# Moving the attention loop's working buffers `L_t` from two slots in `stage` to four slots in `tmp`

A Trainium2 kernel in raw Bass, reviewed for correctness before it was run.

## The reference

~~~python
import numpy as np
import jax
import jax.numpy as jnp
def _softmax(x, axis=-1):
    return jax.nn.softmax(x, axis=axis)
def _gelu(x):
    return jax.nn.gelu(x, approximate=True)
def _silu(x):
    return jax.nn.silu(x)
def _sigmoid(x):
    return jax.nn.sigmoid(x)
def _layernorm(x, axis=-1, eps=1e-05):
    m = jnp.mean(x, axis=axis, keepdims=True)
    v = jnp.var(x, axis=axis, keepdims=True)
    return (x - m) / jnp.sqrt(v + eps)
def _scatter_add(tgt, idx, src, axis=0):
    return tgt.at[idx].add(src)
def _segment_sum(src, seg, n):
    return jax.ops.segment_sum(src, seg, n)
kernel_name = 'mk_adj_resnorm_d1_adj_r2_5f6a17'
def setup_inputs(seed: int=0):
    np.random.seed(seed)
    _w = jnp.asarray
    def _rec_inputs():
        import jax
        import jax.numpy as jnp
        _gk = jax.random.key(seed)
        x = -9.806e-05 + 1 * jax.random.normal(jax.random.fold_in(_gk, 1), (2048, 128), jnp.float32)
        _a = jax.random.bernoulli(jax.random.fold_in(_gk, 2), 0.00195312, (2048, 2048))
        _a = jnp.logical_or(_a, jnp.swapaxes(_a, -1, -2))
        _a = jnp.logical_or(_a, jnp.eye(2048, dtype=bool))
        _af = _a.astype(jnp.float32)
        _af = _af * jax.random.uniform(jax.random.fold_in(_gk, 3), (2048, 2048), jnp.float32, 0.05, 1)
        adj = _af
        return (x, adj)
    x, adj = _rec_inputs()
    def _L0_gnn_setup():
        import jax, jax.numpy as jnp
        import numpy as np
        N_NODE = 2048
        N_FEA_IN = 128
        N_FEA_OUT = 128
        key = jax.random.key(seed)
        k_x, k_a, k_w, k_att = jax.random.split(key, 4)
        stdv_w = 1.0 / np.sqrt(N_FEA_OUT)
        stdv_a = 1.0 / np.sqrt(2 * N_FEA_OUT)
        X = jax.random.normal(k_x, (N_NODE, N_FEA_IN), dtype=jnp.float32)
        A = jax.random.uniform(k_a, (N_NODE, N_NODE), dtype=jnp.float32)
        W = jax.random.uniform(k_w, (N_FEA_IN, N_FEA_OUT), minval=-stdv_w, maxval=stdv_w, dtype=jnp.float32)
        a = jax.random.uniform(k_att, (1, 2 * N_FEA_OUT), minval=-stdv_a, maxval=stdv_a, dtype=jnp.float32)
        return {'X': X, 'A': A, 'W': W, 'a': a}
    _L0_gnn_all = _L0_gnn_setup()
    _L0_gnn_in = {k: v for k, v in _L0_gnn_all.items() if k in ('W', 'a')}
    del _L0_gnn_all
    return {'x': x, 'adj': adj, 'L0_gnn_W': _L0_gnn_in['W'], 'L0_gnn_a': _L0_gnn_in['a']}
def reference(x, adj, L0_gnn_W, L0_gnn_a):
    import jax
    import jax.numpy as jnp
    def _L0_gnn_ref(X, A, W, a):
        import jax, jax.numpy as jnp
        import numpy as np
        N_NODE = 2048
        N_FEA_IN = 128
        N_FEA_OUT = 128
        XW = jnp.matmul(X, W)
        f = W.shape[1]
        s_col = jnp.matmul(XW, a[0, :f])
        s_row = jnp.matmul(XW, a[0, f:])
        Z1 = jax.nn.leaky_relu(s_row[:, None] + s_col[None, :], negative_slope=0.01)
        den = jnp.exp(Z1)
        num = jnp.matmul(A, den)
        att = jnp.where(num != 0, den / jnp.where(num != 0, num, 1.0), 0.0)
        H = jnp.matmul(A, jnp.matmul(att, XW))
        return H
    x = _layernorm(x + _L0_gnn_ref(x, adj, L0_gnn_W, L0_gnn_a), axis=-1)
    return x
_drawn_inputs = setup_inputs
def setup_inputs(seed=0):
    import zlib
    import numpy as np
    out = dict(_drawn_inputs(seed))
    spreads = {}
    factors = {}
    for name, (base, spread) in spreads.items():
        noise = np.random.default_rng([zlib.crc32(name.encode()), seed]).standard_normal(out[name].shape)
        drawn = base * np.exp(spread * noise) if base else spread * noise
        out[name] = jnp.asarray(drawn.astype(out[name].dtype))
    for name, factor in factors.items():
        out[name] = (out[name] * factor).astype(out[name].dtype)
    return out
~~~

## The kernel before

This version passed the check below.

~~~python
import concourse.bass as bass
from concourse import mybir
from contextlib import ExitStack
import numpy as np
P = 128
W = 512
FEAT = 128
SLOPE = 0.01
EPS = 1e-5
TINY = 1e-18
NODES = 2048
NB = NODES // P
NS = 2 * NB - 1
BATCH = tuple((s, min(s + NB // 2, NS)) for s in range(0, NS, NB // 2))
STAIR = NB + 4
LOS = 4
R = 96
DSCALE = 8 * float(np.log(2.0))
def constants():
    q = np.arange(P)
    b = (q % 32) // NB
    cols = [np.where(b == 0, 1.0, SLOPE), np.where(b == 0, q % NB, -(q % NB)), 1.0 - b, -1.0 * b]
    rows = np.concatenate([np.arange(NB) + NB - 1.0, np.arange(NS) * 1.0])
    cst = np.concatenate([np.stack(cols, 1), np.broadcast_to(rows, (P, rows.size))], 1).astype(np.float32)
    before = (q[:, None] < q[None, :]).astype(np.float32)
    ids = np.stack(np.broadcast_arrays(np.arange(NB)[None, :], q[:, None]), 2).astype(np.float32)
    return cst, before, ids
def graph_attention_layernorm(nc, xT, x, adjT, w, wT, a2, cst, before, ids, out):
    F32 = mybir.dt.float32
    F16 = mybir.dt.float16
    BF16 = mybir.dt.bfloat16
    I32 = mybir.dt.int32
    U32 = mybir.dt.uint32
    ALU = mybir.AluOpType
    ACT = mybir.ActivationFunctionType
    AX = mybir.AxisListType
    N = NODES
    NC = N // W
    NP2 = NB // 2
    H = N // 2
    NG = 3
    ctx = ExitStack()
    with ctx:
        def sb(name, shape, dt=F32):
            return ctx.enter_context(nc.sbuf_tensor(name, shape, dt))
        def sem(name):
            return ctx.enter_context(nc.semaphore(name))
        def dram(name, shape, dt=F32):
            return nc.dram_tensor(name, shape, dt, kind="Internal").ap()
        Ahi = sb("Ahi", [P, NB, N], F16)
        Alo = sb("Alo", [P, NB, N], F16)
        stage = sb("stage", [P, NG * H])
        rrow = sb("rrow", [P, N])
        crow = sb("crow", [P, N])
        D = sb("D", [P, 2, NS, P], F16)
        xws = sb("xws", [P, N])
        tmp = sb("tmp", [P, N])
        wgt = sb("wgt", [P, N], F16)
        sums = sb("sums", [P, N], F16)
        E = sb("E", [P, 2, NB, R], F16)
        rcol = sb("rcol", [P, NB])
        ccol = sb("ccol", [P, NB])
        rs = sb("rs", [P, NB])
        cs = sb("cs", [P, NB])
        rank = sb("rank", [P, 2, NB])
        ranku = sb("ranku", [P, NB], U32)
        rest = sb("rest", [P, NB])
        perm = sb("perm", [P, 2, 3, NB], U32)
        onesb = sb("onesb", [P, 1], BF16)
        rslot = sb("rslot", [P, NS])
        cstt = sb("cstt", [P, 4 + NB + NS])
        ident = sb("ident", [P, P])
        a2s = sb("a2s", [P, 2])
        xwp = sb("xwp", [P, 2, FEAT])
        ends = sb("ends", [P, 2, NB])
        sc = sb("sc", [P, 8])
        t16 = sb("t16", [P, 4, NB])
        eexp = sb("eexp", [P, 2, NB])
        steps = sb("steps", [P, 2, NS])
        lohi = sb("lohi", [P, 2, NB], I32)
        jk = sb("jk", [P, NS], I32)
        mask = sb("mask", [P, NB])
        epst = sb("epst", [P, 2])
        stats = sb("stats", [P, NB, 6])
        mv = sb("mv", [P, NB, 2])
        rstd = sb("rstd", [P, NB])
        cj = sb("cj", [P, 2])
        z16 = sb("z16", [P, P], F16)
        xTs = tmp
        wTs = stage[:, N:N + FEAT]
        ws = stage[:, N + FEAT:N + 2 * FEAT]
        wa = stage[:, N + 2 * FEAT:N + 4 * FEAT].rearrange("p (i q) -> p i q", i=2)
        vals = xws[:, 0:5 * NB].bitcast(BF16).rearrange("p (i b v) -> p i b v", i=2, v=5)
        sorted5 = xws[:, 128:128 + 10 * NB].rearrange("p (i b v) -> p i b v", i=2, v=5)
        tie = xws[:, 384:384 + 3 * P // 2].bitcast(BF16).rearrange("p (i q) -> p i q", i=3)
        tri = xws[:, 640:640 + P]
        idt = xws[:, 768:768 + 2 * NB].rearrange("p (b v) -> p b v", v=2)
        flags = [D[:, :, :, :].rearrange("p a s j -> p (a s j)")[:, i * N:(i + 1) * N].bitcast(BF16) for i in range(3)]
        ramp16 = wgt
        st = [stage[:, g * H:(g + 1) * H] for g in range(NG)]
        q_t = [crow[:, 0:W], crow[:, W:2 * W]]
        lz_t = [crow[:, 2 * W:3 * W], crow[:, 3 * W:4 * W]]
        L_t = [stage[:, 0:W], stage[:, W:2 * W]]
        att = [stage[:, (2 + i) * W:(3 + i) * W] for i in range(4)]
        BT = rrow
        Bn = crow
        Bs = xws
        B16 = D[:, :, 0:NB, :]
        HT = rrow
        xs = stage[:, 0:N]
        y = crow[:, :].rearrange("p (b f) -> p b f", b=NB)
        d_xw = dram("d_xw", [N, FEAT])
        d_rs = dram("d_rs", [P, NB])
        d_b = dram("d_b", [N, FEAT])
        ps = ctx.enter_context(nc.psum_tensor("ps", [P, 8, W], F32))
        num = [ps[:, c, :] for c in range(NC)]
        bt = [ps[:, NC + c, :] for c in range(NC)]
        names = """in_w in_x in_c p_wa wa_sb p_row p_col r_even r_odd row_c rcol_sb ccol_sb p_xw xw_sb xw_out const
            ramp vals0 vals1 flags flags_used tied ranked ranked_sb placed found perm_r perm_c rs_out
            ends_in crow_t crow_sb slots_ready mask_ready
            g0 g1 g2 hi_done lo_dve lo_pool e_zero e_ready p_sums sums_hi sums_sb m_ready e_exp v jk_ready d_z d_lz d_exp d_hi d_lo
            w_exp w_m w_hi w_lo xws_in
            cj_ready num_ready q_ready lz_ready sq_done ln_done sub_done exp_done att_ready bt_added xwp_ready
            bt_sb b_t b_sb b_out b_in0 b_in1 bhi_done blo_done ht ht_sb h_t x_in var std y_ready stored""".split()
        S = {n: sem(n) for n in names}
        block = ctx.enter_context(nc.Block())
        def wait_lo(engine, n):
            engine.wait_ge(S["lo_dve"], n + 1 - (n + 1) // LOS)
            if n + 1 >= LOS:
                engine.wait_ge(S["lo_pool"], (n + 1) // LOS)
        def batch(i):
            s0, s1 = BATCH[i]
            o = (i % 2) * (N // 2)
            return (tmp[:, o:o + (s1 - s0) * P], [D[:, d, s0:s1, :].rearrange("p s j -> p (s j)") for d in range(2)], s1)
        def c_steps(n):
            if n < NB // 2:
                return range(2 * n, 2 * n + 2)
            n -= 1
            return range(2 * n, 2 * n + 2) if NB // 2 <= n < NB else range(0)
        @block.sync
        def _(sp):
            sp.dma_start(wTs[:, :], wT).then_inc(S["in_w"], 16)
            sp.dma_start(a2s[:, :], a2).then_inc(S["in_w"], 16)
            sp.dma_start(xTs[:, :], xT).then_inc(S["in_x"], 16)
            sp.dma_start(ws[:, :], w).then_inc(S["in_x"], 16)
            sp.dma_start(tri[:, :], before).then_inc(S["in_c"], 16)
            sp.dma_start(idt[:, :, :], ids).then_inc(S["in_c"], 16)
            sp.dma_start(cstt[:, :], cst).then_inc(S["in_c"], 16)
            sp.wait_ge(S["xw_sb"], 1)
            sp.dma_start(d_xw.rearrange("(b p) f -> p b f", p=P), stage[:, 0:N].rearrange("p (b f) -> p b f", b=NB)
                         ).then_inc(S["xw_out"], 16)
            sp.wait_ge(S["perm_r"], 1)
            sp.dma_start(d_rs, rs[:, :]).then_inc(S["rs_out"], 16)
            sp.wait_ge(S["rs_out"], 16)
            sp.dma_start(ends[:, 0, :], d_rs[0:1, :].to_broadcast([P, NB])).then_inc(S["ends_in"], 16)
            sp.dma_start(ends[:, 1, :], d_rs[P - 1:P, :].to_broadcast([P, NB])).then_inc(S["ends_in"], 16)
            sp.wait_ge(S["bt_added"], NB * NC)
            sp.dma_start(xs.rearrange("p (b f) -> p b f", b=NB), x.rearrange("(b p) f -> p b f", p=P)).then_inc(S["x_in"], 16)
            sp.wait_ge(S["b_out"], 16 * NB)
            for g in range(2):
                sp.dma_start(Bs[:, g * N // 2:(g + 1) * N // 2].rearrange("p (b f) -> p b f", b=NB // 2),
                             d_b.rearrange("(b p) f -> p b f", p=P)[:, g * NB // 2:(g + 1) * NB // 2, :]).then_inc(S[f"b_in{g}"], 16)
            for c in range(NC):
                sp.wait_ge(S["y_ready"], c + 1)
                sp.dma_start(out.rearrange("(b p) f -> p b f", p=P)[:, 4 * c:4 * c + 4, :],
                             y[:, 4 * c:4 * c + 4, :]).then_inc(S["stored"], 16)
            sp.wait_ge(S["stored"], 16 * NC)
        @block.gpsimd
        def _(pool):
            nc.gpsimd.memset(ident[:, :], 1.0).then_inc(S["const"], 1)
            nc.gpsimd.memset(epst[:, 0:1], EPS).then_inc(S["const"], 1)
            nc.gpsimd.memset(epst[:, 1:2], TINY).then_inc(S["const"], 1)
            nc.gpsimd.memset(E[:, :, :, :], 0.0).then_inc(S["e_zero"], 1)
            pool.wait_ge(S["const"], 3)
            nc.gpsimd.affine_select(out=ident[:, :], in_=ident[:, :], compare_op=ALU.is_equal, fill=0.0, base=0,
                                    pattern=[[-1, P]], channel_multiplier=1).then_inc(S["const"], 1)
            nc.gpsimd.iota(ramp16[:, :], pattern=[[1, N]], base=0, channel_multiplier=0,
                           allow_small_or_imprecise_dtypes=True).then_inc(S["ramp"], 1)
            nc.gpsimd.memset(onesb[:, :], 1.0).then_inc(S["const"], 1)
            pool.wait_ge(S["perm_r"], 1)
            pool.wait_ge(S["xw_out"], 16)
            rows = adjT.rearrange("k (h i) -> (k h) i", h=2)
            def fetch(n):
                b, h = divmod(n, 2)
                if n >= NG:
                    wait_lo(pool, n - NG)
                nc.gpsimd.indirect_dma_start(
                    out=st[n % NG], out_offset=None, in_=rows,
                    in_offset=bass.IndirectOffsetOnAxis(ap=perm[:, 0, h, b:b + 1], axis=0)).then_inc(S[f"g{n % NG}"], 16)
            for n in range(NG):
                fetch(n)
            for n in range(2 * NB):
                b, h = divmod(n, 2)
                if n % LOS == LOS - 1:
                    pool.wait_ge(S["hi_done"], n + 1)
                    nc.gpsimd.tensor_tensor(Alo[:, b, h * H:(h + 1) * H], st[n % NG], Ahi[:, b, h * H:(h + 1) * H],
                                            ALU.subtract).then_inc(S["lo_pool"], 1)
                if n + NG < 2 * NB:
                    fetch(n + NG)
                if n == STAIR + 1:
                    pool.wait_ge(S["mask_ready"], 1)
                    pool.wait_ge(S["w_exp"], 1)
                    w3 = tmp[0:R, :].rearrange("p (b j) -> p b j", b=NB)
                    nc.gpsimd.tensor_tensor(w3, w3, mask[0:R, :].unsqueeze(2).to_broadcast([R, NB, P]), ALU.mult
                                            ).then_inc(S["w_m"], 1)
                if n == NB + 2:
                    pool.wait_ge(S["perm_c"], 1)
                if NB + 2 <= n < NB + 2 + NB // 2:
                    for b in range(2 * (n - NB - 2), 2 * (n - NB - 1)):
                        nc.gpsimd.indirect_dma_start(
                            out=xws[:, b * FEAT:(b + 1) * FEAT], out_offset=None, in_=d_xw,
                            in_offset=bass.IndirectOffsetOnAxis(ap=perm[:, 1, 2, b:b + 1], axis=0)).then_inc(S["xws_in"], 16)
            pool.wait_ge(S["d_z"], NS)
            def pair(J0, first):
                for u in range(2):
                    for c in range(NC):
                        t = (J0 + u) * NC + c
                        if c == 0:
                            if not first:
                                pool.wait_ge(S["q_ready"], t - NC)
                            nc.gpsimd.tensor_copy(cj[:, u:u + 1], cs[:, bass.ds(J0 + u, 1)]).then_inc(S["cj_ready"], 1)
                            pool.wait_ge(S["cj_ready"], J0 + u + 1)
                        if not (first and u == 0 and c < 2):
                            pool.wait_ge(S["lz_ready"], t - 1)
                        nc.gpsimd.tensor_tensor(q_t[c % 2], rrow[:, c * W:(c + 1) * W],
                                                cj[:, u:u + 1].to_broadcast([P, W]), ALU.add).then_inc(S["q_ready"], 1)
            pair(0, True)
            with pool.Fori(1, NP2) as p:
                pair(2 * p, False)
            for b in range(NB):
                if b % 4 == 0:
                    pool.wait_ge(S["b_sb"], b // 4 + 1)
                nc.gpsimd.indirect_dma_start(
                    out=d_b, out_offset=bass.IndirectOffsetOnAxis(ap=ranku[:, b:b + 1], axis=0),
                    in_=Bn[:, b * FEAT:(b + 1) * FEAT], in_offset=None).then_inc(S["b_out"], 16)
        def transpose_back(pe, c):
            pe.wait_ge(S["ht_sb"], c + 1)
            for b in range(4 * c, 4 * c + 4):
                mm = nc.tensor.transpose(num[c][:, (b % 4) * P:(b % 4 + 1) * P], HT[:, b * P:(b + 1) * P], ident[:, :])
            mm.then_inc(S["h_t"], 1)
        @block.tensor
        def _(pe):
            pe.wait_ge(S["in_w"], 32)
            nc.tensor.matmul(bt[0][:, 0:2], wTs[:, :], a2s[:, :], start=True, stop=True).then_inc(S["p_wa"], 1)
            pe.wait_ge(S["in_x"], 32)
            pe.wait_ge(S["wa_sb"], 1)
            pe.wait_ge(S["const"], 4)
            for i in (1, 0):
                if i == 0:
                    pe.wait_ge(S["r_even"], 2)
                    pe.wait_ge(S["r_odd"], 2)
                for c in range(NC):
                    nc.tensor.matmul(num[c], wa[:, i, :], xTs[:, c * W:(c + 1) * W], start=True, stop=True).then_inc(S["p_row"], 1)
                if i == 0:
                    pe.wait_ge(S["row_c"], 1)
                for b in range(NB):
                    if i and b % 4 == 0:
                        h, c = divmod(b // 4, 2)
                        pe.wait_ge(S["r_odd"] if c else S["r_even"], h + 1)
                    mm = nc.tensor.transpose(bt[2 + i][:, 32 * b:32 * b + 32], (rrow if i else crow)[0:32, b * P:(b + 1) * P],
                                             ident[0:32, 0:32])
                mm.then_inc(S["p_col"], 1)
            for b in range(NB):
                mm = nc.tensor.matmul(num[b // 4][:, (b % 4) * P:(b % 4 + 1) * P], xTs[:, b * P:(b + 1) * P], ws[:, :],
                                      start=True, stop=True)
            mm.then_inc(S["p_xw"], 1)
            def sort_step(i, step):
                f = i * 2 * NB + step
                fl = flags[f % 3]
                b = step % NB
                if i and b == 0:
                    pe.wait_ge(S["ranked_sb"] if step < NB else S["placed"], 1)
                pe.wait_ge(S["flags"], f + 1)
                for kb in range(NB):
                    if step < NB:
                        mm = nc.tensor.matmul(bt[0][:, kb:kb + 1], fl[:, kb * P:(kb + 1) * P], onesb[:, :],
                                              start=(b == 0 and kb == 0), stop=(b == NB - 1), skip_group_check=True)
                    else:
                        mm = nc.tensor.matmul(bt[1][:, 5 * kb:5 * kb + 5], fl[:, kb * P:(kb + 1) * P], vals[:, i, b, :],
                                              start=(b == 0 and kb == 0), stop=(b == NB - 1), skip_group_check=True)
                if step < NB:
                    mm = nc.tensor.matmul(bt[0][:, b:b + 1], tie[:, f % 3, :], onesb[:, :], start=False, stop=(b == NB - 1),
                                          skip_group_check=True)
                mm.then_inc(S["flags_used"], 1)
            pe.wait_ge(S["const"], 5)
            for step in range(2 * NB):
                sort_step(0, step)
            pe.wait_ge(S["xw_sb"], 1)
            for n in range(2 * NB):
                for step in c_steps(n):
                    sort_step(1, step)
                if n == NB + 2:
                    pe.wait_ge(S["perm_c"], 1)
                    for b in range(NB):
                        mm = nc.tensor.matmul(bt[b // 4][:, (b % 4) * P:(b % 4 + 1) * P], cs[:, b:b + 1].to_broadcast([P, P]),
                                              ident[:, :], start=True, stop=True)
                    mm.then_inc(S["crow_t"], 1)
                if n == 0:
                    pe.wait_ge(S["e_ready"], 2)
                b, h = divmod(n, 2)
                wait_lo(pe, n)
                for c in (2 * h, 2 * h + 1):
                    for i, (e, a) in enumerate(((0, Ahi), (0, Alo), (1, Ahi))):
                        mm = nc.tensor.matmul(ps[0:R, c, :], E[:, e, b, :], a[:, b, c * W:(c + 1) * W],
                                              start=(b == 0 and i == 0), stop=(b == NB - 1 and i == 2))
                if b == NB - 1:
                    mm.then_inc(S["p_sums"], 1)
            def add_bt(J, u, c, first, last):
                t = J * NC + c
                if c == 0:
                    pe.wait_ge(S["xwp_ready"], J + 1)
                pe.wait_ge(S["att_ready"], t + 1)
                nc.tensor.matmul(bt[c], xwp[:, u, :], att[c], start=first, stop=last).then_inc(S["bt_added"], 1)
            pe.wait_ge(S["w_lo"], 1)
            pe.wait_ge(S["d_lo"], len(BATCH))
            LAG = 3
            def ends_of(J):
                return (pe.value_load(lohi[0:1, 0, bass.ds(J, 1)], min_val=0, max_val=NB - 1),
                        pe.value_load(lohi[0:1, 1, bass.ds(J, 1)], min_val=1, max_val=NB))
            def pair(J0, first, last):
                for u in range(2):
                    J = J0 + u
                    if u == 0:
                        lo, hi1 = ends_of(J)
                    else:
                        lo, hi1 = lo_next, hi1_next
                    for c in range(NC):
                        if u == 0 and c == NC - 1:
                            lo_next, hi1_next = ends_of(J + 1)
                        t = J * NC + c
                        if first and u == 0:
                            pe.wait_ge(S["sums_sb"], c + 1)
                        else:
                            pe.wait_ge(S["att_ready"], t - NC + 1)
                        nc.tensor.matmul(num[c], wgt[0:R, bass.ds(J * P, P)], sums[0:R, c * W:(c + 1) * W],
                                         start=True, stop=False, skip_group_check=True)
                        with pe.Fori(lo, hi1) as k:
                            slot = J + (NB - 1) - k
                            for i, (d, a) in enumerate(((0, Ahi), (0, Alo), (1, Ahi))):
                                nc.tensor.matmul(num[c], D[:, d, bass.ds(slot, 1), :], a[:, bass.ds(k, 1), c * W:(c + 1) * W],
                                                 start=False, stop=(i == 2), skip_group_check=True)
                        nc.tensor.matmul(num[c][:, 0:1], z16[:, :], z16[:, 0:1], start=False, stop=True,
                                         skip_group_check=True).then_inc(S["num_ready"], 1)
                        if not (first and u == 0 and c < LAG):
                            pu, pc = divmod(u * NC + c - LAG, NC)
                            add_bt(J0 + pu, pu % 2, pc, first and pu == 0, last and pu == 1)
            pair(0, True, False)
            with pe.Fori(1, NP2 - 1) as p:
                pair(2 * p, False, False)
            pair(NB - 2, False, True)
            def transpose_b(c):
                pe.wait_ge(S["bt_sb"], c + 1)
                for b in range(4 * c, 4 * c + 4):
                    mm = nc.tensor.transpose(num[c][:, (b % 4) * P:(b % 4 + 1) * P], BT[:, b * P:(b + 1) * P], ident[:, :])
                mm.then_inc(S["b_t"], 1)
            for c in range(NC - LAG, NC):
                add_bt(NB - 1, 1, c, False, True)
                transpose_b(c - 1)
            transpose_b(NC - 1)
            for c in range(NC):
                for k in range(NB):
                    if c == 0 and k % (NB // 2) == 0:
                        pe.wait_ge(S["blo_done"], k // (NB // 2) + 1)
                    for i, (d, a) in enumerate(((0, Ahi), (0, Alo), (1, Ahi))):
                        mm = nc.tensor.matmul(bt[c], B16[:, d, k, :], a[:, k, c * W:(c + 1) * W],
                                              start=(k == 0 and i == 0), stop=(k == NB - 1 and i == 2))
                mm.then_inc(S["ht"], 1)
                if c:
                    transpose_back(pe, c - 1)
            transpose_back(pe, NC - 1)
        @block.scalar
        def _(act):
            nc.scalar.preload_act_table_set("natural_log_exp_and_others")
            for c in (0, 2):
                act.wait_ge(S["p_row"], c + 1)
                nc.scalar.copy(rrow[:, c * W:(c + 1) * W], num[c]).then_inc(S["r_even"], 1)
            act.wait_ge(S["p_row"], 2 * NC)
            nc.scalar.copy(crow[:, :], ps[:, 0:4, :].rearrange("p c w -> p (c w)")).then_inc(S["row_c"], 1)
            act.wait_ge(S["p_xw"], 1)
            nc.scalar.copy(stage[:, 0:N], ps[:, 0:4, :].rearrange("p c w -> p (c w)")).then_inc(S["xw_sb"], 1)
            act.wait_ge(S["m_ready"], 1)
            nc.scalar.activation(eexp[:, 0, :], rs[:, :], ACT.Exp, bias=sc[:, 0:1]).then_inc(S["e_exp"], 1)
            nc.scalar.activation(eexp[:, 1, :], rs[:, :], ACT.Exp, bias=sc[:, 1:2], scale=SLOPE).then_inc(S["e_exp"], 1)
            for n in range(2 * NB):
                b, h = divmod(n, 2)
                act.wait_ge(S[f"g{n % NG}"], 16 * (n // NG + 1))
                nc.scalar.copy(Ahi[:, b, h * H:(h + 1) * H], st[n % NG]).then_inc(S["hi_done"], 1)
                if n == NB + 2:
                    act.wait_ge(S["crow_t"], 1)
                    nc.scalar.copy(crow[:, :], ps[:, 4:8, :].rearrange("p c w -> p (c w)")).then_inc(S["crow_sb"], 1)
                if n == STAIR + 1:
                    act.wait_ge(S["slots_ready"], 1)
                    nc.scalar.activation(tmp[0:R, :], crow[0:R, :], ACT.Exp, bias=sc[0:R, 6:7], scale=cstt[0:R, 0:1]
                                         ).then_inc(S["w_exp"], 1)
                    jc = nc.values_load_multi_w_load_instructions(
                        jk[0:1, :], engines=[mybir.EngineType.Activation], min_val=0, max_val=(NB - 1) * P,
                        skip_runtime_bounds_check_because="a multiple of 128 below N")[1]
                if n == STAIR + 2:
                    act.wait_ge(S["w_m"], 1)
                    nc.scalar.copy(wgt[0:R, :], tmp[0:R, :]).then_inc(S["w_hi"], 1)
                for i in range(len(BATCH)):
                    z, _, s1 = batch(i)
                    if n == STAIR + 3 + 2 * i:
                        if i == 0:
                            act.wait_ge(S["w_lo"], 1)
                        if i >= 2:
                            act.wait_ge(S["d_lo"], i - 1)
                        for s in range(BATCH[i][0], s1):
                            o = (s - BATCH[i][0]) * P
                            nc.scalar.activation(z[:, o:o + P], crow[:, bass.ds(jc[s], P)], ACT.Identity, bias=rslot[:, s:s + 1]
                                                 ).then_inc(S["d_z"], 1)
                    if n == STAIR + 4 + 2 * i:
                        act.wait_ge(S["d_lz"], i + 1)
                        nc.scalar.activation(z, z, ACT.Exp, bias=sc[:, 5:6]).then_inc(S["d_exp"], 1)
            for c in range(NC):
                act.wait_ge(S["p_sums"], c // 2 + 1)
                nc.scalar.copy(sums[0:R, c * W:(c + 1) * W], ps[0:R, c, :]).then_inc(S["sums_hi"], 1)
            act.wait_ge(S["xws_in"], 16 * NB)
            def exp_of(t, c):
                act.wait_ge(S["sub_done"], t + 1)
                nc.scalar.activation(L_t[c % 2], L_t[c % 2], ACT.Exp, bias=sc[:, 4:5]).then_inc(S["exp_done"], 1)
            def pair(J0, first):
                for u in range(2):
                    J = J0 + u
                    for c in range(NC):
                        t = J * NC + c
                        if c == 0:
                            if not first:
                                act.wait_ge(S["bt_added"], (J - 1) * NC)
                            nc.scalar.copy(xwp[:, u, :], xws[:, bass.ds(J * FEAT, FEAT)]).then_inc(S["xwp_ready"], 1)
                        act.wait_ge(S["num_ready"], t + 1)
                        if not (first and u == 0 and c < 2):
                            act.wait_ge(S["att_ready"], t - 1)
                        nc.scalar.activation(L_t[c % 2], num[c], ACT.Square, scale=1.0 / 256).then_inc(S["sq_done"], 1)
                        act.wait_ge(S["sq_done"], t + 1)
                        nc.scalar.activation(L_t[c % 2], L_t[c % 2], ACT.Ln, bias=epst[:, 1:2]).then_inc(S["ln_done"], 1)
                        if not (first and u == 0 and c == 0):
                            exp_of(t - 1, c + 1)
            pair(0, True)
            with act.Fori(1, NP2) as p:
                pair(2 * p, False)
            exp_of(NB * NC - 1, 1)
            def b_out(c):
                act.wait_ge(S["b_t"], c + 1)
                nc.scalar.activation(Bn[:, c * W:(c + 1) * W], num[c], ACT.Identity).then_inc(S["b_sb"], 1)
            for c in range(NC):
                act.wait_ge(S["bt_added"], (NB - 1) * NC + c + 1)
                nc.scalar.activation(BT[:, c * W:(c + 1) * W], bt[c], ACT.Identity).then_inc(S["bt_sb"], 1)
                if c:
                    b_out(c - 1)
            b_out(NC - 1)
            for g in range(2):
                act.wait_ge(S[f"b_in{g}"], 16)
                nc.scalar.copy(B16[:, 0, g * NB // 2:(g + 1) * NB // 2, :].rearrange("p b f -> p (b f)"),
                               Bs[:, g * N // 2:(g + 1) * N // 2]).then_inc(S["bhi_done"], 1)
            for c in range(NC):
                act.wait_ge(S["ht"], c + 1)
                nc.scalar.copy(HT[:, c * W:(c + 1) * W], bt[c]).then_inc(S["ht_sb"], 1)
            for c in range(NC):
                act.wait_ge(S["var"], c + 1)
                nc.scalar.activation(rstd[:, 4 * c:4 * c + 4], mv[:, 4 * c:4 * c + 4, 1], ACT.Sqrt, bias=epst[:, 0:1]
                                     ).then_inc(S["std"], 1)
        @block.vector
        def _(dve):
            chain = [0]
            def link(ins):
                chain[0] += 1
                ins.then_inc(S["v"], 1)
                dve.wait_ge(S["v"], chain[0])
            V = nc.vector
            dve.wait_ge(S["p_wa"], 1)
            V.tensor_copy(wa[:, :, :], bt[0][:, 0:2].unsqueeze(2).to_broadcast([P, 2, P])).then_inc(S["wa_sb"], 1)
            for c in (1, 3):
                dve.wait_ge(S["p_row"], c + 1)
                V.tensor_copy(rrow[:, c * W:(c + 1) * W], num[c]).then_inc(S["r_odd"], 1)
            dve.wait_ge(S["in_c"], 48)
            link(V.memset(z16[:, :], 0.0))
            def values(i, col):
                link(V.tensor_copy(vals[:, i, :, 0:2], idt[:, :, :]))
                link(V.tensor_copy(vals[:, i, :, 2], col[:, :]))
                link(V.tensor_tensor(rest[:, :], col[:, :], vals[:, i, :, 2], ALU.subtract))
                link(V.tensor_copy(vals[:, i, :, 3], rest[:, :]))
                link(V.tensor_tensor(rest[:, :], rest[:, :], vals[:, i, :, 3], ALU.subtract))
                link(V.tensor_copy(vals[:, i, :, 4], rest[:, :]))
            def sort_step(i, row, col, step):
                f = i * 2 * NB + step
                fl = flags[f % 3]
                b = step % NB
                if f >= 3:
                    dve.wait_ge(S["flags_used"], f - 2)
                if step < NB:
                    v = col[:, b:b + 1]
                    m = (b + 1) * P
                    V.tensor_scalar(fl[:, 0:m], row[:, 0:m], v, None, ALU.is_lt)
                    if m < N:
                        V.tensor_scalar(fl[:, m:N], row[:, m:N], v, None, ALU.is_le)
                    V.scalar_tensor_tensor(tie[:, f % 3, :], row[:, b * P:m], v, tri[:, :], ALU.is_equal, ALU.mult
                                           ).then_inc(S["flags"], 1)
                else:
                    V.tensor_scalar(fl[:, :], ramp16[:, :], rank[:, i, b:b + 1], None, ALU.is_equal).then_inc(S["flags"], 1)
            def fetch_ranks(i):
                dve.wait_ge(S["flags_used"], i * 2 * NB + NB)
                if i == 0:
                    link(V.tensor_copy(ranku[:, :], bt[0][:, 0:NB]))
                V.tensor_copy(rank[:, i, :], bt[0][:, 0:NB]).then_inc(S["ranked_sb"], 1)
                dve.wait_ge(S["ranked_sb"], i + 1)
            def fetch_places(i, out_col, done):
                dve.wait_ge(S["flags_used"], (i + 1) * 2 * NB)
                s5 = sorted5[:, i, :, :]
                V.tensor_copy(s5.rearrange("p b v -> p (b v)"), bt[1][:, 0:5 * NB]).then_inc(S["placed"], 1)
                dve.wait_ge(S["placed"], i + 1)
                link(V.scalar_tensor_tensor(rest[:, :], s5[:, :, 0], float(P), s5[:, :, 1], ALU.mult, ALU.add))
                V.tensor_scalar(perm[:, i, 0, :], rest[:, :], 2.0, None, ALU.mult)
                V.tensor_scalar(perm[:, i, 1, :], rest[:, :], 2.0, 1.0, ALU.mult, ALU.add)
                link(V.tensor_copy(perm[:, i, 2, :], rest[:, :]))
                link(V.tensor_tensor(rest[:, :], s5[:, :, 3], s5[:, :, 4], ALU.add))
                V.tensor_tensor(out_col[:, :], rest[:, :], s5[:, :, 2], ALU.add).then_inc(S[done], 1)
                dve.wait_ge(S[done], 1)
            dve.wait_ge(S["p_col"], 1)
            V.tensor_copy(rcol[:, :], bt[3][:, 0:W:W // NB]).then_inc(S["rcol_sb"], 1)
            dve.wait_ge(S["rcol_sb"], 1)
            dve.wait_ge(S["r_even"], 2)
            dve.wait_ge(S["r_odd"], 2)
            dve.wait_ge(S["ramp"], 1)
            values(0, rcol)
            for step in range(2 * NB):
                if step == NB:
                    fetch_ranks(0)
                sort_step(0, rrow, rcol, step)
            fetch_places(0, rs, "perm_r")
            link(V.tensor_reduce(sc[:, 7:8], rrow[:, :], AX.X, ALU.max))
            link(V.tensor_scalar(sc[:, 0:1], sc[:, 7:8], -1.0, None, ALU.mult))
            V.tensor_scalar(sc[:, 1:2], sc[:, 7:8], -SLOPE, None, ALU.mult).then_inc(S["m_ready"], 1)
            dve.wait_ge(S["row_c"], 1)
            dve.wait_ge(S["p_col"], 2)
            V.tensor_copy(ccol[:, :], bt[2][:, 0:W:W // NB]).then_inc(S["ccol_sb"], 1)
            dve.wait_ge(S["ccol_sb"], 1)
            values(1, ccol)
            dve.wait_ge(S["e_exp"], 2)
            dve.wait_ge(S["e_zero"], 1)
            Ef = [E[:, d, :, :].rearrange("p b r -> p (b r)") for d in range(2)]
            for d in range(2):
                for g in range(3):
                    for br in range(2):
                        o = 32 * g + NB * br
                        dst = Ef[d][:, o:o + (R + 1) * (NB - 1) + 1:R + 1]
                        if d == 0:
                            i = V.tensor_copy(dst, eexp[:, br, :])
                        else:
                            i = V.tensor_tensor(dst, eexp[:, br, :], Ef[0][:, o:o + (R + 1) * (NB - 1) + 1:R + 1], ALU.subtract)
                i.then_inc(S["e_ready"], 1)
                dve.wait_ge(S["e_ready"], d + 1)
            def staircase():
                dve.wait_ge(S["ends_in"], 32)
                dve.wait_ge(S["crow_sb"], 1)
                rmax, rmin = ends[:, 0, :], ends[:, 1, :]
                cmax, cmin = crow[:, 0:N:P], crow[:, P - 1:N:P]
                link(V.tensor_tensor(sc[:, 2:3], ends[:, 0, 0:1], crow[:, 0:1], ALU.add))
                link(V.scalar_tensor_tensor(sc[:, 3:4], sc[:, 2:3], SLOPE, sc[:, 2:3], ALU.mult, ALU.max))
                link(V.tensor_scalar(sc[:, 4:5], sc[:, 3:4], -1.0, None, ALU.mult))
                link(V.tensor_scalar(sc[:, 5:6], sc[:, 3:4], -1.0, DSCALE, ALU.mult, ALU.add))
                link(V.scalar_tensor_tensor(sc[:, 6:7], ends[:, 0, 0:1], cstt[:, 0:1], sc[:, 5:6], ALU.mult, ALU.add))
                jk3 = tmp[:, 0:NB * NB].rearrange("p (j k) -> p j k", j=NB)
                for o, (re, ce, op) in enumerate(((rmin, cmin, ALU.is_gt), (rmax, cmax, ALU.is_le))):
                    link(V.tensor_tensor(jk3, ce.unsqueeze(2).to_broadcast([P, NB, NB]), re.unsqueeze(1).to_broadcast([P, NB, NB]), ALU.add))
                    link(V.tensor_scalar(jk3, jk3, 0.0, None, op))
                    link(V.tensor_reduce(t16[:, o, :], jk3, AX.X, ALU.add))
                lo, hi = t16[:, 0, :], t16[:, 1, :]
                link(V.tensor_scalar(lo, lo, float(NB - 1), None, ALU.min))
                link(V.tensor_scalar(hi, hi, -1.0, float(NB - 1), ALU.mult, ALU.add))
                link(V.tensor_tensor(hi, hi, lo, ALU.max))
                link(V.tensor_copy(lohi[:, 0, :], lo))
                link(V.tensor_scalar(lohi[:, 1, :], hi, 1.0, None, ALU.add))
                link(V.tensor_scalar(t16[:, 2, :], lo, cstt[:, 2:3], None, ALU.mult))
                link(V.scalar_tensor_tensor(t16[:, 2, :], hi, cstt[:, 3:4], t16[:, 2, :], ALU.mult, ALU.add))
                V.tensor_scalar(mask[:, :], t16[:, 2, :], cstt[:, 1:2], None, ALU.is_gt).then_inc(S["mask_ready"], 1)
                dve.wait_ge(S["mask_ready"], 1)
            def staircase_slots():
                lo = t16[:, 0, :]
                link(V.tensor_tensor(t16[:, 2, :], cstt[:, 4:4 + NB], lo, ALU.subtract))
                s3 = tmp[:, 0:NS * NB].rearrange("p (s j) -> p s j", s=NS)
                ramp = cstt[:, 4 + NB:4 + NB + NS]
                link(V.tensor_tensor(s3, t16[:, 2, :].unsqueeze(1).to_broadcast([P, NS, NB]),
                                     ramp.unsqueeze(2).to_broadcast([P, NS, NB]), ALU.is_lt))
                link(V.tensor_reduce(steps[:, 0, :], s3, AX.X, ALU.add))
                link(V.tensor_scalar(steps[:, 0, :], steps[:, 0, :], float(NB - 1), None, ALU.min))
                link(V.tensor_tensor(steps[:, 1, :], steps[:, 0, :], ramp, ALU.subtract))
                link(V.tensor_scalar(steps[:, 1, :], steps[:, 1, :], float(NB - 1), 0.0, ALU.add, ALU.max))
                link(V.tensor_scalar(steps[:, 1, :], steps[:, 1, :], float(NB - 1), None, ALU.min))
                link(V.tensor_scalar(jk[:, :], steps[:, 0, :], float(P), None, ALU.mult))
                link(V.tensor_tensor(s3, steps[:, 1, :].unsqueeze(2).to_broadcast([P, NS, NB]),
                                     ramp[:, 0:NB].unsqueeze(1).to_broadcast([P, NS, NB]), ALU.is_equal))
                link(V.tensor_tensor(s3, s3, rs[:, :].unsqueeze(1).to_broadcast([P, NS, NB]), ALU.mult))
                V.tensor_reduce(rslot[:, :], s3, AX.X, ALU.add).then_inc(S["slots_ready"], 1)
            def leaky_relu(i):
                z, _, s1 = batch(i)
                dve.wait_ge(S["d_z"], s1)
                V.scalar_tensor_tensor(z, z, SLOPE, z, ALU.mult, ALU.max).then_inc(S["d_lz"], 1)
            def den_halves(i):
                z, (hi16, lo16), _ = batch(i)
                dve.wait_ge(S["d_exp"], i + 1)
                link(V.tensor_copy(hi16, z))
                V.tensor_tensor(lo16, z, hi16, ALU.subtract).then_inc(S["d_lo"], 1)
            for n in range(2 * NB):
                if n == NB // 2:
                    fetch_ranks(1)
                for step in c_steps(n):
                    sort_step(1, crow, ccol, step)
                if n == NB + 1:
                    fetch_places(1, cs, "perm_c")
                if n == STAIR:
                    staircase()
                if n == STAIR + 1:
                    staircase_slots()
                if n == STAIR + 3:
                    dve.wait_ge(S["w_hi"], 1)
                    V.tensor_tensor(wgt[64:R, :], tmp[64:R, :], wgt[64:R, :], ALU.subtract).then_inc(S["w_lo"], 1)
                for i in range(len(BATCH)):
                    if n == STAIR + 4 + 2 * i:
                        leaky_relu(i)
                    if n == STAIR + 5 + 2 * i:
                        den_halves(i)
                if n % LOS < LOS - 1:
                    b, h = divmod(n, 2)
                    dve.wait_ge(S["hi_done"], n + 1)
                    V.tensor_tensor(Alo[:, b, h * H:(h + 1) * H], st[n % NG], Ahi[:, b, h * H:(h + 1) * H],
                                    ALU.subtract).then_inc(S["lo_dve"], 1)
            for c in range(NC):
                dve.wait_ge(S["sums_hi"], c + 1)
                V.tensor_tensor(sums[32:64, c * W:(c + 1) * W], ps[32:64, c, :], sums[32:64, c * W:(c + 1) * W],
                                ALU.subtract).then_inc(S["sums_sb"], 1)
            def att_of(t, c, first):
                dve.wait_ge(S["exp_done"], t + 1)
                if not first:
                    dve.wait_ge(S["bt_added"], t - NC + 1)
                V.scalar_tensor_tensor(att[c], num[c], 1.0 / 256, L_t[c % 2], ALU.mult, ALU.mult).then_inc(S["att_ready"], 1)
            def pair(J0, first):
                for u in range(2):
                    J = J0 + u
                    for c in range(NC):
                        t = J * NC + c
                        dve.wait_ge(S["q_ready"], t + 1)
                        if not (first and u == 0 and c < 2):
                            dve.wait_ge(S["sub_done"], t - 1)
                        V.scalar_tensor_tensor(lz_t[c % 2], q_t[c % 2], SLOPE, q_t[c % 2], ALU.mult, ALU.max).then_inc(S["lz_ready"], 1)
                        dve.wait_ge(S["lz_ready"], t + 1)
                        dve.wait_ge(S["ln_done"], t + 1)
                        V.tensor_tensor(L_t[c % 2], lz_t[c % 2], L_t[c % 2], ALU.subtract).then_inc(S["sub_done"], 1)
                        if not (first and u == 0 and c == 0):
                            att_of(t - 1, (c - 1) % NC, first and (u == 0 or c == 0))
            pair(0, True)
            with dve.Fori(1, NP2) as p:
                pair(2 * p, False)
            att_of(NB * NC - 1, NC - 1, False)
            for g in range(2):
                dve.wait_ge(S["bhi_done"], g + 1)
                gb = slice(g * NB // 2, (g + 1) * NB // 2)
                V.tensor_tensor(B16[:, 1, gb, :].rearrange("p b f -> p (b f)"), Bs[:, g * N // 2:(g + 1) * N // 2],
                                B16[:, 0, gb, :].rearrange("p b f -> p (b f)"), ALU.subtract).then_inc(S["blo_done"], 1)
            dve.wait_ge(S["x_in"], 16)
            dve.wait_ge(S["b_out"], 16 * NB)
            for c in range(NC):
                dve.wait_ge(S["h_t"], c + 1)
                blocks = range(4 * c, 4 * c + 4)
                yc = y[:, 4 * c:4 * c + 4, :].rearrange("p b f -> p (b f)")
                link(V.tensor_tensor(yc, xs[:, c * W:(c + 1) * W], num[c], ALU.add))
                for b in blocks:
                    i = V.bn_stats(stats[:, b, :], y[:, b, :])
                link(i)
                for b in blocks:
                    i = V.bn_aggr(mv[:, b, :], stats[:, b, :])
                i.then_inc(S["var"], 1)
                dve.wait_ge(S["std"], c + 1)
                link(V.reciprocal(rstd[:, 4 * c:4 * c + 4], rstd[:, 4 * c:4 * c + 4]))
                for b in blocks:
                    i = V.tensor_scalar(y[:, b, :], y[:, b, :], mv[:, b, 0:1], rstd[:, b:b + 1], ALU.subtract, ALU.mult)
                i.then_inc(S["y_ready"], 1)
def kernel(x, adj, L0_gnn_W, L0_gnn_a):
    import concourse.bacc as bacc
    from concourse.bass_utils import run_bass_kernel_spmd
    x, w, a = np.asarray(x), np.asarray(L0_gnn_W), np.asarray(L0_gnn_a)
    cst, before, ids = constants()
    arrays = {
        "xT": np.ascontiguousarray(x.T),
        "x": np.ascontiguousarray(x),
        "adjT": np.ascontiguousarray(np.asarray(adj).T),
        "w": np.ascontiguousarray(w),
        "wT": np.ascontiguousarray(w.T),
        "a2": np.ascontiguousarray(a.reshape(2, FEAT).T),
        "cst": np.ascontiguousarray(cst),
        "before": before,
        "ids": np.ascontiguousarray(ids),
    }
    nc = bacc.Bacc("TRN2", target_bir_lowering=False, num_devices=1)
    args = [nc.dram_tensor(n, v.shape, mybir.dt.from_np(v.dtype), kind="ExternalInput").ap() for n, v in arrays.items()]
    args.append(nc.dram_tensor("out", x.shape, mybir.dt.float32, kind="ExternalOutput").ap())
    graph_attention_layernorm(nc, *args)
    r = run_bass_kernel_spmd(nc, [arrays], core_ids=[0])
    return r.results[0]["out"]
~~~

## The change

The attention loop passes each 512-column tile through Square, Ln, subtract, Exp and a final multiply in a working buffer `L_t`. The change gives each column chunk its own buffer, four slices of `tmp`, which is idle once the den slots have been built. The Scalar engine then waits only for the tile four steps back instead of two, so it can run further ahead of the Vector engine. One wait on `d_lo` before the loop hands `tmp` over.

~~~diff
--- before.py
+++ after.py
@@ -99,9 +99,9 @@
         ramp16 = wgt
         st = [stage[:, g * H:(g + 1) * H] for g in range(NG)]
         q_t = [crow[:, 0:W], crow[:, W:2 * W]]
         lz_t = [crow[:, 2 * W:3 * W], crow[:, 3 * W:4 * W]]
-        L_t = [stage[:, 0:W], stage[:, W:2 * W]]
+        L_t = [tmp[:, i * W:(i + 1) * W] for i in range(NC)]
         att = [stage[:, (2 + i) * W:(3 + i) * W] for i in range(4)]
         BT = rrow
         Bn = crow
         Bs = xws
@@ -415,11 +415,12 @@
             for c in range(NC):
                 act.wait_ge(S["p_sums"], c // 2 + 1)
                 nc.scalar.copy(sums[0:R, c * W:(c + 1) * W], ps[0:R, c, :]).then_inc(S["sums_hi"], 1)
             act.wait_ge(S["xws_in"], 16 * NB)
+            act.wait_ge(S["d_lo"], len(BATCH))
             def exp_of(t, c):
                 act.wait_ge(S["sub_done"], t + 1)
-                nc.scalar.activation(L_t[c % 2], L_t[c % 2], ACT.Exp, bias=sc[:, 4:5]).then_inc(S["exp_done"], 1)
+                nc.scalar.activation(L_t[c], L_t[c], ACT.Exp, bias=sc[:, 4:5]).then_inc(S["exp_done"], 1)
             def pair(J0, first):
                 for u in range(2):
                     J = J0 + u
                     for c in range(NC):
@@ -428,19 +429,19 @@
                             if not first:
                                 act.wait_ge(S["bt_added"], (J - 1) * NC)
                             nc.scalar.copy(xwp[:, u, :], xws[:, bass.ds(J * FEAT, FEAT)]).then_inc(S["xwp_ready"], 1)
                         act.wait_ge(S["num_ready"], t + 1)
-                        if not (first and u == 0 and c < 2):
-                            act.wait_ge(S["att_ready"], t - 1)
-                        nc.scalar.activation(L_t[c % 2], num[c], ACT.Square, scale=1.0 / 256).then_inc(S["sq_done"], 1)
+                        if not (first and u == 0):
+                            act.wait_ge(S["att_ready"], t - NC + 1)
+                        nc.scalar.activation(L_t[c], num[c], ACT.Square, scale=1.0 / 256).then_inc(S["sq_done"], 1)
                         act.wait_ge(S["sq_done"], t + 1)
-                        nc.scalar.activation(L_t[c % 2], L_t[c % 2], ACT.Ln, bias=epst[:, 1:2]).then_inc(S["ln_done"], 1)
+                        nc.scalar.activation(L_t[c], L_t[c], ACT.Ln, bias=epst[:, 1:2]).then_inc(S["ln_done"], 1)
                         if not (first and u == 0 and c == 0):
-                            exp_of(t - 1, c + 1)
+                            exp_of(t - 1, (c - 1) % NC)
             pair(0, True)
             with act.Fori(1, NP2) as p:
                 pair(2 * p, False)
-            exp_of(NB * NC - 1, 1)
+            exp_of(NB * NC - 1, NC - 1)
             def b_out(c):
                 act.wait_ge(S["b_t"], c + 1)
                 nc.scalar.activation(Bn[:, c * W:(c + 1) * W], num[c], ACT.Identity).then_inc(S["b_sb"], 1)
             for c in range(NC):
@@ -632,9 +633,9 @@
             def att_of(t, c, first):
                 dve.wait_ge(S["exp_done"], t + 1)
                 if not first:
                     dve.wait_ge(S["bt_added"], t - NC + 1)
-                V.scalar_tensor_tensor(att[c], num[c], 1.0 / 256, L_t[c % 2], ALU.mult, ALU.mult).then_inc(S["att_ready"], 1)
+                V.scalar_tensor_tensor(att[c], num[c], 1.0 / 256, L_t[c], ALU.mult, ALU.mult).then_inc(S["att_ready"], 1)
             def pair(J0, first):
                 for u in range(2):
                     J = J0 + u
                     for c in range(NC):
@@ -644,9 +645,9 @@
                             dve.wait_ge(S["sub_done"], t - 1)
                         V.scalar_tensor_tensor(lz_t[c % 2], q_t[c % 2], SLOPE, q_t[c % 2], ALU.mult, ALU.max).then_inc(S["lz_ready"], 1)
                         dve.wait_ge(S["lz_ready"], t + 1)
                         dve.wait_ge(S["ln_done"], t + 1)
-                        V.tensor_tensor(L_t[c % 2], lz_t[c % 2], L_t[c % 2], ALU.subtract).then_inc(S["sub_done"], 1)
+                        V.tensor_tensor(L_t[c], lz_t[c % 2], L_t[c], ALU.subtract).then_inc(S["sub_done"], 1)
                         if not (first and u == 0 and c == 0):
                             att_of(t - 1, (c - 1) % NC, first and (u == 0 or c == 0))
             pair(0, True)
             with dve.Fori(1, NP2) as p:
~~~

## The check

The check is the build for the chip, then a run in the instruction-level simulator with its race detector on. The run must end, and the outputs must be finite and agree with the reference within bounds. The ways it can end:

A. it passes
B. a data race: two accesses to the same memory (SBUF, PSUM or DRAM) that nothing orders, a PSUM bank conflict among them
C. a semaphore race: a wait that different increments can meet, or an increment or clear that is not ordered with a wait and can change what the wait sees
D. deadlock or hang: instructions wait on each other for ever, whether the build finds the cycle, the simulator stops, or the run times out
E. NaN or inf turns up in an output or on the way
F. wrong values: finite, but they differ from the reference by more than the check allows
G. a read of memory that was never written or still holds another tile's data, or an access out of bounds
H. the build refuses the kernel: no space, an operand or instruction that the hardware rules do not allow, or a check of the builder such as low-precision accumulation
I. the chip stops the program with an error

## The review, before the run

**Handover of `tmp`, the largest new risk.** The four slots cover all of `tmp`, which earlier held `xTs`, the staircase scratch, `w3` and the batch `z`.
- `BATCH` is (0,8), (8,16), (16,24), (24,31), so `d_lo` reaches 4. `den_halves` runs at n = 25, 27, 29 and 31, all inside the 32 trips.
- Each `d_lo` increment sits on the subtract, the last reader of its `z`. The copy before it is closed by `link`.
- The new `act.wait_ge(S["d_lo"], len(BATCH))` therefore orders all `z` reads before the first Square.
- The other old users are closed too. ACT has already waited on `p_xw` (`xTs`), `slots_ready` (`s3`), `w_m` (Pool's `w3`) and `w_lo` (DVE's read of `tmp[64:R]`).
- No code after the loop and its tails touches `tmp`.

**Can the new wait hang?** DVE produces the fourth `d_lo` at n = 31, before its `sums` work. It needs only `d_exp` 4, which ACT issues at n = 30. PE already waits for the same count. There is no cycle.

**Slot reuse in the loop.** Tile t uses `L_t[c]` with c = t mod 4.
- The previous last reader is `att_of(t-4)`. Square(t) waits `att_ready >= t - NC + 1` = t-3, which means att 0 to t-4 are complete.
- At t = 4 the value is 1. At t = 8, the first `Fori` trip, it is 5. Both are right.
- Tiles 0 to 3 skip the wait and use fresh slots.
- DVE alone increments `att_ready`, once per tile and in order.

**Indices.** All five uses changed: Square, Ln and the subtract use `L_t[c]`; `exp_of(t - 1, (c - 1) % NC)` and `att_of(t - 1, (c - 1) % NC, ...)` agree, giving slot 3 at c = 0. The tails use `NC - 1` = 3 for tile 63 on both engines. No `L_t[c % 2]` is left.

**Chain within one tile.** Square is followed by the `sq_done` self-wait, Ln, `ln_done`, subtract, `sub_done`, Exp, `exp_done` and att. Every link remains, with counts t+1.

**What the old, tighter wait covered by accident.**
- `q_t` is guarded by `lz_ready >= t-1` and `lz_t` by `sub_done >= t-1`. Both remain two-deep and neither depends on the ACT wait.
- `xwp` is guarded by `bt_added`, and `att[c]` by `bt_added >= t-NC+1`.
- PE overwrites `num[c]` only after `att_ready` covers the tile four back. That att comes after that tile's Square through the chain.

**PSUM banks.** ACT can reach Square(t+1) once Exp(t-1), and so subtract(t-1), is done. DVE may then still be in att(t-2). The distance is 3, so the banks differ modulo 4. Distance 4 is excluded by the `att_ready` wait. The PSUM page of the Trainium skill counts even two reads of one bank and quadrant by different engines as a collision, so this distance matters, and it holds.

**The freed part of `stage`.** `stage[:, 0:2*W]` now lies idle until `xs`. That DMA waits `bt_added >= NB * NC`. PE got there after `wait_lo` on every gather, so old staging reads are ordered. `att[0]` and `att[1]`, which `xs` also covers, have been consumed by then.

**After the loop.** `exp_of(NB * NC - 1, NC - 1)` still makes ACT wait for `sub_done` 64 before it overwrites `rrow` and `crow`. No late `q_t`, `lz_t` or `rrow` read is exposed.

**Build and numerics.** There is no new allocation: `tmp` is [P, 2048] fp32 and the slices are 512 wide and aligned. The wait expression `t - NC + 1` already appears on PE and DVE. The arithmetic per element is unchanged, including the TINY bias in Ln.

The least trusted place is the relaxed `att_ready` wait together with the ACT/DVE distance over four `num` banks. With numbers it closes.

Chances: A 93, B 3, C 1, D 1, E 0.5, F 0.5, G 0.5, H 0.5, I 0.

Forecast: A.

## The result

The version passed the check.

## Which parts matter

Each of these was run through the same check:

- the change without its part at lines 419 to 421 (from `def exp_of(t, c):`) of the kernel before: failed with a data race ("RaceCondition: Single-core race (core 0) / WRITE(tmp) without proper synchronization with prior op WRITE(tmp) which is Activation instruction #92, but this WRITE is only synchronized with Activation instructions through #90. / Prior Instruction I-3641 : ACT Activation wait:S[sub_done]>=3 out=[dt.float32@tmp_set:[[2048, 128], [1, 512]]] in=[dt.float32@tmp_set:[[2048, 128], [1, 512]], dt.float32@sc_set+4:[[8, 128], [1, 1]], 1, 0] func=ActivationFunctionType.Exp  update:S[exp_done]++1")
- the change without its part at lines 432 to 438 (from `if not (first and u == 0 and c < 2):`) of the kernel before: was refused by the build ("IndexError: list index out of range /   line 371, in graph_attention_layernorm: @block.scalar /   line 440, in _: pair(0, True)")
- the change without its part at lines 636 to 636 (from `V.scalar_tensor_tensor(att[c], num[c], 1.0 / 256, L_t[c % 2], ALU.mult`) of the kernel before: failed with a data race ("RaceCondition: Single-core race (core 0) / WRITE(tmp) without proper synchronization with prior op READ(tmp) which is DVE instruction #258, but this WRITE is only synchronized with DVE instructions through #254. / Prior Instruction I-4286 : DVE TensorScalarPtr wait:S[exp_done]>=3 out=[dt.float32@stage_set+2048:[[3072, 128], [1, 512]]] in=[dt.float32@ps_set+1024:[[4096, 128], [1, 512]], 0.00390625, dt.float32@tmp_set:[[2048, 128], [1, 512]]] op0=AluOpType.mult reverse0=False op1=AluOpType.mult reverse1=False apply_transpose=False is_tensor_scalar_addr=Fal")

## Why

**Slot agreement.** Square, Ln, subtract, Exp and att must all use the same `L_t[c]` for a tile. Two runs show what one stale index does.

- Without the part at lines 419 to 421, Exp stays on `L_t[c % 2]`. The prior instruction has `wait:S[sub_done]>=3`, so it is Exp of tile 2, and its output is at the start of `tmp`: slot 0 instead of slot 2.
- Counting ACT's instructions in `pair(0, True)` back from Exp of tile 2 (#92), Ln of tile 3 is #91 and Square of tile 3 is #90. The accused write is synchronised only through #90. That fits Square of tile 4, which writes slot 0 and whose latest wait on ACT's own work is `sq_done` for tile 3.
- Without the part at line 636, att of tile 2 (`exp_done>=3`) reads slot 0. Counting back from #258 gives subtract 3, lz 3, att 1 and then subtract 2 at #254. Subtract 2 is what Exp of tile 2 waits for, and Square of tile 4 follows that Exp on ACT.

In the passing version slot 0 is last read by att 0, which finishes well before Square of tile 4.

**Index argument.** The old call `exp_of(t - 1, c + 1)` was safe only because the body took `% 2`. With the part at lines 432 to 438 left out, c = 3 passes 4 to the four-element `L_t`. The build refused it with "IndexError: list index out of range". The new `(c - 1) % NC` gives 0 to 3.

**Slot reuse.** `act.wait_ge(S["att_ready"], t - NC + 1)` asks for att of tile t-4, the last reader of the slot. The code orders this a second time. PE waits for the same `att_ready` count before it writes `num[c]`, and ACT waits `num_ready >= t + 1` before Square. For tile 4, #254 is already later than att 0. Removing only the relaxed wait was not run.

**Handover of `tmp`.** `den_halves` last reads `tmp` in the subtract that increments `d_lo`. The new wait covers all four batches. PE also has `pe.wait_ge(S["d_lo"], len(BATCH))` before the loop, and ACT's first Square waits for `num_ready`. The new wait therefore looks redundant by the code. The part at lines 419 to 421 starts at an unchanged line, so it very likely includes this inserted wait. Its run complained about an Exp and not about a read of `z`. That agrees with redundancy but does not prove it, since the Exp index was reverted as well.

**PSUM.** Square of t+1 follows Exp of t-1 on ACT, which follows subtract of t-1 on DVE. DVE may still be in att of t-2. That is three tiles apart, so the two engines are in different `num` banks, and the detector reported nothing.

**Not settled.** No run isolates either wait, and no timing is shown, so whether ACT runs further ahead is open. With `num_ready` and `sub_done` still in place, any gain may be small.

## On a chip

The Trainium skill's ScalarE page measures `exp` off by up to 165 ULP, and Exp and Ln both sit in this loop. The change moves their buffers without altering that arithmetic. Nothing shown times the kernel on a chip.

## The review in hindsight

The forecast of A was right. The step that decided it was the list of all five uses of `L_t`, with the remark that `exp_of(t - 1, (c - 1) % NC)` and `att_of(t - 1, (c - 1) % NC, ...)` agree. The runs with parts left out failed on exactly such mismatches.

The review's ordering claims hold, but one point went unsaid. The review says of the `d_lo` wait that it "therefore orders all `z` reads before the first Square", and names the relaxed `att_ready` wait, together with the ACT/DVE bank distance, as the place of least trust. Both orders, of the `z` reads and of the slot reuse, already come through PE, which waits for `d_lo` and for `att_ready` before the work that raises `num_ready`. The review notes the PE `d_lo` wait only to rule out a hang. It thus put part of its doubt on a wait that the code duplicates, while the indices, which it closed in a few words, were where the left-out parts broke.

## What to carry to other kernels

When a rotating buffer goes from two slots to four, list every instruction that names it and every call argument that a modulo used to fold. One use left on the old modulus gave a data race in two runs, and one unfolded argument gave an IndexError at build. Count the reuse wait against the new depth, because a wait four tiles back does not by itself cover an access that still lands in a slot used two tiles ago. To narrow down the accused access in a race report, count instruction numbers back along the prior instruction's engine to the last one the access is synchronised with, then look for an access whose waits reach just that far.
